# A change to a kernel

A Trainium2 kernel in Tile. Each change is traced through the code before it is run; then its result is given, and at the end why.

## The inputs

From the reference program:

~~~python
kernel_name = 'mk_decoder_postln_d4_seqx_r8_1b4884'
~~~

The reference program's inputs, by name, type and shape:

~~~text
x: float32 [128, 64, 128]
ctx_1024: float32 [128, 64, 128]
mask_BxS2_ik0: int32 [128, 64]
mask_Bx1xSxS2_bk0: bool [128, 1, 64, 64]
L0_attn_gate_w: float32 [128, 8]
L0_attn_gate_b: float32 [8]
L0_attn_w1: float32 [8, 128, 512]
L0_attn_b1: float32 [8, 512]
L0_attn_w2: float32 [8, 512, 128]
L0_attn_b2: float32 [8, 128]
L0_xattn_Wq: float32 [128, 128]
L0_xattn_bq: float32 [128]
L0_xattn_Wk: float32 [128, 128]
L0_xattn_bk: float32 [128]
L0_xattn_Wv: float32 [128, 128]
L0_xattn_bv: float32 [128]
L0_ffn_W1: float32 [512, 128]
L0_ffn_b1: float32 [512]
L0_ffn_W2: float32 [128, 512]
L0_ffn_b2: float32 [128]
L1_attn_Wq: float32 [128, 128]
L1_attn_Wk: float32 [128, 128]
L1_attn_Wv: float32 [128, 128]
L1_attn_Wo: float32 [128, 128]
L1_attn_lambda_q1: float32 [8]
L1_attn_lambda_k1: float32 [8]
L1_attn_lambda_q2: float32 [8]
L1_attn_lambda_k2: float32 [8]
L1_xattn_W_q: float32 [128, 128]
L1_xattn_W_k: float32 [128, 128]
L1_xattn_W_v: float32 [128, 128]
L1_xattn_b_v: float32 [128]
L1_xattn_W_o: float32 [128, 128]
L1_xattn_b_o: float32 [128]
L1_ffn_router_w: float32 [32, 128]
L1_ffn_router_b: float32 [32]
L1_ffn_weights1: float32 [32, 128, 32]
L1_ffn_bias1: float32 [32, 32]
L1_ffn_weights2: float32 [32, 32, 128]
L1_ffn_bias2: float32 [32, 128]
L2_attn_Wq: float32 [128, 128]
L2_attn_Wk: float32 [64, 128]
L2_attn_Wv: float32 [64, 128]
L2_attn_Wo: float32 [128, 128]
L2_attn_bo: float32 [128]
L2_xattn_q_w: float32 [128, 128]
L2_xattn_q_b: float32 [128]
L2_xattn_k_w: float32 [128, 128]
L2_xattn_k_b: float32 [128]
L2_xattn_v_w: float32 [128, 128]
L2_xattn_v_b: float32 [128]
L2_ffn_dw_kernel: float32 [128, 1, 3]
L2_ffn_dw_bias: float32 [128]
L2_ffn_pw_w: float32 [128, 128]
L2_ffn_pw_b: float32 [128]
L2_ffn_router_w: float32 [8, 128]
L2_ffn_router_b: float32 [8]
L2_ffn_expert_w: float32 [8, 128, 128]
L2_ffn_expert_b: float32 [8, 128]
L2_ffn_out_w: float32 [128, 128]
L2_ffn_out_b: float32 [128]
L2_ffn_norm_w: float32 [128]
L2_ffn_ff_down_w: float32 [32, 128]
L2_ffn_ff_down_b: float32 [32]
L2_ffn_ff_up_w: float32 [128, 32]
L2_ffn_ff_up_b: float32 [128]
L3_attn_W_qkva: float32 [384, 128]
L3_attn_gamma: float32 [128]
L3_xattn_Wq: float32 [128, 128]
L3_xattn_bq: float32 [128]
L3_xattn_Wk: float32 [128, 128]
L3_xattn_bk: float32 [128]
L3_xattn_Wv: float32 [128, 128]
L3_xattn_bv: float32 [128]
L3_xattn_Wo: float32 [128, 128]
L3_xattn_bo: float32 [128]
L3_ffn_wg: float32 [128, 8]
L3_ffn_W1: float32 [8, 128, 512]
L3_ffn_b1: float32 [8, 512]
L3_ffn_W2: float32 [8, 512, 128]
L3_ffn_b2: float32 [8, 128]
~~~

## The kernel

This version passes the check below. Parts that the changes do not touch are left out, as marked.

~~~python
import math
from contextlib import ExitStack, nullcontext
import numpy as np
import concourse.bass as bass
import concourse.tile as tile
from concourse import mybir
from concourse.masks import make_identity
from concourse._compat import with_exitstack
F32 = mybir.dt.float32
BF16 = mybir.dt.bfloat16
I32 = mybir.dt.int32
U8 = mybir.dt.uint8
AF = mybir.ActivationFunctionType
ALU = mybir.AluOpType
AX = mybir.AxisListType
PSUM = bass.MemoryType.PSUM
DRAM = bass.MemoryType.DRAM
P = 128
B, S, D = 128, 64, 128
NTOK = B * S
TPC = 4
CT = TPC * P
BPC = CT // S
NC = NTOK // CT
H, HD = 16, 8
FF, FK = 512, 4
E8, E32 = 8, 32
CAP = int(NTOK / E8 * 1.25) + 1
TMAX = 40
GR = 256
MOE_BATCHES = [range(0, 3), range(3, 8), range(8, 16)]
SWITCH_BATCHES = [range(0, 10), range(10, 16)]
LAMBDA_INIT = 0.8 - 0.6 * math.exp(-0.3 * 1)
LN_EPS = 1e-5
NEG = -1e30
SELBIG = float(2.0**100)
RSQRT_SEED = 1597463007.0
SPACES = {
# ... lines 39 to 42 left out
LAYER_WEIGHTS = ["l0x", "l0f", "l1a", "l1x", "l1f", "l2a", "l2x", "l2f", "l3a", "l3x"]
def _rope_tables():
    f32 = np.float32
    inv = (1.0 / 10000.0 ** (np.arange(0, HD, 2, dtype=f32) / f32(HD))).astype(f32)
    pos = np.arange(S, dtype=f32)
    freqs = np.repeat(pos[:, None] * inv[None, :], 2, axis=-1)
    sv = ((np.arange(0, HD, 2, dtype=f32) + f32(0.4 * HD)) / f32(1.4 * HD)).astype(f32)
    power = (pos - S // 2) / f32(512.0)
    sc = (sv[None, :] ** power[:, None]).astype(f32)
    sc = np.concatenate([sc, sc], axis=-1)
    c, s = np.cos(freqs), np.sin(freqs)
    rows = [np.tile(t.T, (H, 1)) for t in (c * sc, s * sc, c * (1.0 / sc), s * (1.0 / sc))]
    return np.stack(rows, 1).astype(f32)
def _constants():
# ... lines 57 to 61 left out
    hmask = (p[:, None] // HD % 4 == np.arange(4)[None]).astype(f32)
    vm2 = (par[:, None] == np.arange(2)[None]).astype(f32)
    rev8 = np.broadcast_to(E8 - np.arange(E8), (P, E8)).astype(f32)
    rev32 = np.broadcast_to(E32 - np.arange(E32), (P, E32)).astype(f32)
    iota = np.broadcast_to(np.arange(P), (P, P)).astype(f32)
    token = (P * np.arange(NTOK // P)[None] + p[:, None]).astype(f32)
    out["small"] = np.concatenate([hmask, vm2, rev8, rev32, iota, token], 1)
    g, r = p // 32, p % 32
    at = r[:, None] + 32 * np.arange(2)[None]
# ... lines 71 to 77 left out
    one = (r[:, None] == np.arange(32)[None]).astype(f32)
# ... lines 79 to 92 left out
_SMALL = {}
_o = 0
for _n, _w in (("hmask", 4), ("vm2", 2), ("rev8", 8), ("rev32", 32), ("iota", P), ("token", NTOK // P)):
    _SMALL[_n] = (_o, _o + _w)
    _o += _w
def _square(w):
    return w.reshape(P, -1, P)
def _tall(w):
    return w.reshape(-1, P, P).transpose(1, 0, 2)
_WEIGHTS = {
# ... lines 103 to 114 left out
    "l2f": lambda i: [
# ... lines 116 to 118 left out
        np.tile(i["L2_ffn_ff_up_w"].T, (4, 1))[:, None, :],
# ... lines 120 to 123 left out
_NBLOCKS = {"l0x": 3, "l0f": 8, "l1a": 6, "l1x": 4, "l1f": 16, "l2a": 4, "l2x": 3, "l2f": 11, "l3a": 3, "l3x": 4}
_COLS = [
# ... lines 126 to 135 left out
    ("downb", 1, lambda i: np.tile(i["L2_ffn_ff_down_b"], 4)[:, None]),
# ... lines 137 to 146 left out
_ROWS = [
# ... lines 148 to 161 left out
_ROW_WIDTH = {"gateb": 8, "l1frb": 32, "l2frb": 8, "lam": 32}
def _spans(names_widths):
    at, o = {}, 0
    for n, w in names_widths:
        at[n] = (o, o + w)
        o += w
    return at, o
_COL_AT, _NCOL = _spans([(n, w) for n, w, _ in _COLS])
_ROW_AT, _NROW = _spans([(n, _ROW_WIDTH.get(n, P)) for n, _ in _ROWS])
# ... lines 171 to 189 left out
def tile_decoder(ctx: ExitStack, tc: tile.TileContext, a, out):
    nc = tc.nc
    const = ctx.enter_context(tc.tile_pool(name="const", bufs=1))
    slots = ctx.enter_context(tc.tile_pool(name="slots", bufs=1))
    space = ctx.enter_context(tc.tile_pool(name="space", bufs=2))
    sm = ctx.enter_context(tc.tile_pool(name="sm", bufs=2))
    psA = ctx.enter_context(tc.tile_pool(name="psA", bufs=5, space=PSUM))
    psB = ctx.enter_context(tc.tile_pool(name="psB", bufs=3, space=PSUM))
    dram = ctx.enter_context(tc.tile_pool(name="dram", bufs=1, space=DRAM))
    mm = nc.tensor.matmul
    V, A, G = nc.vector, nc.scalar, nc.gpsimd
# ... lines 201 to 203 left out
    def resident(name, shape, src, eng=None):
        t = const.tile(shape, F32, tag=name, name=name)
        (eng or nc.sync).dma_start(out=t, in_=src)
        return t
    def work(tag, shape=(P, 512), name=None, dt=F32):
        width, bufs = SPACES[tag]
        t = space.tile([P, width], F32, tag=tag, name=name or tag, bufs=bufs)
        n = math.prod(shape[1:])
        t = t if dt == F32 else t.bitcast(dt)
        t = t[: shape[0], :n]
        if len(shape) > 2:
            ax = "abcd"[: len(shape) - 1]
            t = t.rearrange(f"p ({' '.join(ax)}) -> p {' '.join(ax)}", **dict(zip(ax[1:], shape[2:])))
        return t
    X = [const.tile([P, TPC, D], F32, tag=f"x{c}", name=f"x{c}") for c in range(NC)]
# ... lines 219 to 222 left out
    def slot(n, shape, name):
        return slots.tile(list(shape), F32, tag=f"slot{n}", name=name)
# ... lines 225 to 228 left out
    W = {}
    def load_weights(n):
        if 0 < n < 11:
            name = LAYER_WEIGHTS[n - 1]
            parts = []
            for o in range(0, _NBLOCKS[name], 8):
                k = min(8, _NBLOCKS[name] - o)
                parts.append(work("wts", (P, k, P), f"w_{name}{o}"))
                nc.sync.dma_start(out=parts[-1], in_=a["w_" + name][:, o : o + k, :])
            W[n] = parts[0] if len(parts) == 1 else parts
    def table(name, shape, src):
        t = work("tab", shape, name)
        nc.sync.dma_start(out=t, in_=src)
        return t
    def col(n):
        return cols[:, _COL_AT[n][0] : _COL_AT[n][1]]
    def row(n):
        return rows[:, _ROW_AT[n][0] : _ROW_AT[n][1]]
    def sc(n):
        return small[:, _SMALL[n][0] : _SMALL[n][1]]
    ident = const.tile([P, P], F32, tag="ident", name="ident")
    make_identity(nc, ident)
    def bank(name):
        return psB.tile([P, 512], F32, tag="m", name=name)
    def wide(name):
        return psA.tile([P, 512], F32, tag="s", name=name)
    def transposed(src, name, bias=None, scale=None, pad=False):
        ps = bank(f"{name}_ps")
        for t in range(TPC):
            nc.tensor.transpose(ps[:, t * P : (t + 1) * P], src[:, t, :], ident)
        dst = work(name)
        if bias is not None:
            A.activation(dst, ps, AF.Identity, bias=bias)
        elif scale is not None:
            A.activation(dst, ps, AF.Identity, scale=scale)
        else:
            A.copy(dst, ps)
        return dst
    def rsqrt(v, n, name):
        y = sm.tile([P, n], F32, tag=f"rsy{n}", name=f"{name}_y")
        u = sm.tile([P, n], F32, tag=f"rsu{n}", name=f"{name}_u", bufs=1)
        b = sm.tile([P, n], I32, tag=f"rsb{n}", name=f"{name}_b", bufs=1)
        V.tensor_single_scalar(b, v.bitcast(I32), 1, ALU.logical_shift_right)
        V.tensor_scalar(y.bitcast(I32), b, -1.0, RSQRT_SEED, ALU.mult, ALU.add)
        for _ in range(3):
            V.tensor_tensor(u, y, y, ALU.mult)
            V.scalar_tensor_tensor(u, u, -0.5, v, ALU.mult, ALU.mult)
            V.scalar_tensor_tensor(y, u, 1.5, y, ALU.add, ALU.mult)
        return y
    def ln_stats(r, v):
        st = sm.tile([P, TPC, 6], F32, tag="lnst", name="lnst")
        mv = sm.tile([P, TPC, 2], F32, tag="lnmv", name="lnmv")
        for t in range(TPC):
            V.bn_stats(st[:, t, :], r[:, t, :])
        for t in range(TPC):
            V.bn_aggr(mv[:, t, :], st[:, t, :])
        V.tensor_scalar(v, mv[:, :, 1], LN_EPS, None, ALU.add)
        return mv
    def ln_apply(c, r, mv, y, store=False, on_act=False):
        if on_act:
            s = sm.tile([P, TPC], F32, tag="lns", name="lns")
            V.scalar_tensor_tensor(s, mv[:, :, 0], -1.0, y, ALU.mult, ALU.mult)
        for t in range(TPC):
            if on_act:
                A.activation(X[c][:, t, :], r[:, t, :], AF.Identity, bias=s[:, t : t + 1], scale=y[:, t : t + 1])
            else:
                G.tensor_scalar(X[c][:, t, :], r[:, t, :], mv[:, t, 0:1], y[:, t : t + 1], ALU.subtract, ALU.mult)
        if store:
            nc.sync.dma_start(out=out_v[c], in_=X[c])
    def layernorm(c, r, store=False, on_act=False):
        v = sm.tile([P, TPC], F32, tag="lnv", name="lnv")
        mv = ln_stats(r, v)
        ln_apply(c, r, mv, rsqrt(v, TPC, "ln"), store, on_act)
    def with_bias(c, name):
        xb = work("r", (P, TPC, D), "xb")
        G.tensor_tensor(xb, X[c], row(name)[:, None, :].to_broadcast([P, TPC, D]), ALU.add)
        return xb
    def added(c, y, base=None):
        r = work("r", (P, TPC, D)) if base is None else base
        V.tensor_tensor(r, y.rearrange("p (t d) -> p t d", t=TPC), X[c] if base is None else base, ALU.add)
        return r
    def add_norm(c, y, base=None):
        layernorm(c, added(c, y, base))
    def pipelined(items, first, second):
        state = None
        for i in items:
            new = first(i)
            if state is not None:
                second(*state)
            state = (i, new)
        second(*state)
    def first_of(l, n, revn, shape, name, s=None, oh=None):
        m = sm.tile([P, TMAX, 1], F32, tag="fo_m", name=f"{name}_m")[:, : shape[1]]
        full = [*shape, n]
        V.tensor_reduce(m[:, :, 0], l, AX.X, ALU.max)
        if s is None:
            s = sm.tile(full, F32, tag=f"fo_s{shape[1]}_{n}", name=f"{name}_s")
            oh = sm.tile(full, F32, tag=f"fo_o{shape[1]}_{n}", name=f"{name}_o", bufs=4)
        V.tensor_tensor(s, l, m.to_broadcast(full), ALU.is_equal)
        V.tensor_tensor(s, s, sc(revn)[:, None, :].to_broadcast(full), ALU.mult)
        k = sm.tile([P, TMAX, 1], F32, tag="fo_k", name=f"{name}_k")[:, : shape[1]]
        V.tensor_reduce(k[:, :, 0], s, AX.X, ALU.max)
        V.tensor_tensor(oh, s, k.to_broadcast(full), ALU.is_equal)
        return oh, m
    def logits(srcT, w, n, bias, name, l=None):
        ps = bank(f"{name}_ps")
        for t in range(TPC):
            mm(ps[:, t * n : (t + 1) * n], srcT[:, t * P : (t + 1) * P], w, start=True, stop=True)
        if l is None:
            l = sm.tile([P, TPC, n], F32, tag=f"lg{n}", name=name)
        v = ps[:, : TPC * n].rearrange("p (t e) -> p t e", t=TPC)
        V.tensor_tensor(l, v, bias[:, None, :].to_broadcast([P, TPC, n]), ALU.add)
        return l
    def top2(R, n):
        full = [P, n, E8]
        l, s, o1, o2, w = (R[:, k] for k in range(5))
        _, m1 = first_of(l, E8, "rev8", [P, n], "t21", s, o1)
        V.scalar_tensor_tensor(l, o1, NEG, l, ALU.mult, ALU.add)
        _, m2 = first_of(l, E8, "rev8", [P, n], "t22", s, o2)
        d = sm.tile([P, n, 1], F32, tag="t2d", name="t2d")
        V.tensor_tensor(d, m1, m2, ALU.subtract)
        A.activation(d, d, AF.Tanh, scale=0.5)
        V.tensor_tensor(w, o1, o2, ALU.add)
        V.tensor_tensor(s, o1, o2, ALU.subtract)
        V.tensor_tensor(s, s, d.to_broadcast(full), ALU.mult)
        V.tensor_tensor(w, w, s, ALU.add)
        V.tensor_scalar(w, w, 0.5, None, ALU.mult)
        return w
    class Sorted:
        def __init__(s, which, top, batches, src, wg, bias, act, cap=None, store=False):
            s.which, s.top, s.batches, s.src, s.wg, s.bias, s.act, s.cap, s.store = which, top, batches, src, wg, bias, act, cap, store
            s.at, s.loaded, s.done, s.carry = {}, {}, set(), None
            s.rout = [dram.tile([s.count(b) * GR, D], F32, tag=f"{which}_rout{b}", name=f"{which}_rout{b}") for b in range(len(batches))]
            s.items = [(b, g) for b in range(len(batches)) for g in range(s.count(b))]
            s.n, s.last, s.yo_ins = 0, None, None
        def count(s, b):
            return (s.top * len(s.batches[b]) * CT + E8 * (GR - 1)) // GR
        def plan_steps(s, b):
            return 4 + len(s.batches[b]) * (1 + s.top)
        def plan(s, b):
            cs, K = s.batches[b], s.top
            T, G_ = len(cs) * TPC, s.count(b)
            full = [P, T, E8]
            per = 1024 // (T * E8)
            R = [work("tab", (P, per, T * E8), f"plan{n}") for n in range(2)]
            LG, sc_, o1, ahead, ts, x, *more = (R[k // per][:, k % per].rearrange("p (t e) -> p t e", t=T) for k in range(2 * per))
            o2, oh = more[:2] if K == 2 else (None, o1)
            def gate(i, xT):
                ps = bank("lg_ps")
                for t in range(TPC):
                    mm(ps[:, t * E8 : (t + 1) * E8], xT[:, t * P : (t + 1) * P], col(s.wg), start=True, stop=True)
                to, l = LG[:, i * TPC : (i + 1) * TPC], ps[:, : TPC * E8].rearrange("p (t e) -> p t e", t=TPC)
                if s.bias:
                    V.tensor_tensor(to, l, row(s.bias)[:, None, :].to_broadcast([P, TPC, E8]), ALU.add)
                else:
                    V.tensor_copy(to, l)
# ... lines 385 to 393 left out
            share = sm.tile([P, 2, TMAX], F32, tag=f"plw{b}", name="plw", bufs=1)[:, :K, :T]
            _, m1 = first_of(LG, E8, "rev8", [P, T], "p1", sc_, o1)
            if K == 2:
                V.scalar_tensor_tensor(LG, o1, NEG, LG, ALU.mult, ALU.add)
                _, m2 = first_of(LG, E8, "rev8", [P, T], "p2", sc_, o2)
                d = sm.tile([P, TMAX], F32, tag="pld", name="pld", bufs=1)[:, :T]
                V.tensor_tensor(d, m1[:, :, 0], m2[:, :, 0], ALU.subtract)
                A.activation(share[:, 0], d, AF.Sigmoid)
                A.activation(share[:, 1], d, AF.Sigmoid, scale=-1.0)
                V.tensor_tensor(oh, o1, o2, ALU.add)
            else:
                V.tensor_tensor(x, LG, m1.to_broadcast(full), ALU.subtract)
                A.activation(x, x, AF.Exp)
                V.tensor_reduce(share[:, 0], x, AX.X, ALU.add)
                V.reciprocal(share[:, 0], share[:, 0])
# ... lines 409 to 418 left out
            n = sm.tile([P, 3, E8], F32, tag="pln", name="pln")
            ni = sm.tile([P, E8], I32, tag="plni", name="plni")
# ... lines 421 to 424 left out
            V.tensor_tensor_scan(n[:, 1], ones[:, :E8], n[:, 0], 0.0, ALU.mult, ALU.add)
            V.tensor_tensor(n[:, 2], n[:, 1], n[:, 0], ALU.subtract)
            V.tensor_scalar(n[:, 2], n[:, 2], float(GR), None, ALU.mult)
            if s.cap:
                carry = sm.tile([P, E8], F32, tag="plr", name="plr")
                if s.carry is None:
                    V.tensor_copy(carry, ahead[:, T - 1, :])
                else:
                    V.tensor_tensor(carry, ahead[:, T - 1, :], s.carry, ALU.add)
            V.tensor_tensor(ahead, ahead, ts, ALU.subtract)
            V.tensor_tensor(ahead, ahead, inn[:, : T * E8].rearrange("p (t e) -> p t e", t=T), ALU.add)
            pos = sm.tile([P, 2, TMAX], F32, tag="plp", name="plp", bufs=1)[:, :K, :T]
# ... lines 437 to 446 left out
            where = sm.tile([P, 2, TMAX], I32, tag=f"pli{b}", name="pli", bufs=1)[:, :K, :T]
# ... lines 448 to 451 left out
            hl = sm.tile([P, 2, 2, TMAX], I32, tag="plhi", name="plhi", bufs=1)[:, :, :K, :T]
            hf = sm.tile([P, 2, 2, TMAX], F32, tag="plhf", name="plhf", bufs=1)[:, :, :K, :T]
# ... lines 454 to 457 left out
            V.tensor_tensor(
                cmp, n[:, 1][:, None, :].to_broadcast([P, G_, E8]), sc("iota")[:, :G_, None].to_broadcast([P, G_, E8]), ALU.is_le
            )
            gf = sm.tile([P, 40], F32, tag="plg", name="plg", bufs=1)[:, :G_]
            whose = sm.tile([P, 40], I32, tag=f"plh{b}", name="plh", bufs=1)[:, :G_]
# ... lines 463 to 467 left out
            tf = sm.tile([P, 80], F32, tag="pltf", name="pltf", bufs=1)[:, :nb]
            def place(one, first):
                ps = bank("tok_ps")[:, :nb]
                for t in range(TPC):
                    mm(ps, one[:, t, 0, :], one[:, t, 1, :nb], start=(t == 0), stop=(t == TPC - 1))
                if first:
                    V.tensor_copy(tf, ps)
                else:
                    V.tensor_tensor(tf, tf, ps, ALU.add)
            behind = None
            for i in range(len(cs)):
                for k in range(K):
                    one = work("wts", (P, TPC, 2, P), "one")
                    for t in range(TPC):
                        n_ = i * TPC + t
                        V.tensor_scalar(one[:, t, 0, :], sc("iota"), hf[:, 1, k, n_ : n_ + 1], None, ALU.is_equal)
                        tok = sc("token")[:, s.first(b) + n_ : s.first(b) + n_ + 1]
                        V.tensor_scalar(one[:, t, 1, :nb], sc("iota")[:, :nb], hf[:, 0, k, n_ : n_ + 1], tok, ALU.is_equal, ALU.mult)
                    if behind is not None:
                        place(behind, (i, k) == (0, 1) or (K == 1 and i == 1))
# ... lines 488 to 490 left out
            tokens = sm.tile([P, 80], I32, tag=f"plt{b}", name="plt", bufs=1)[:, :nb]
# ... lines 492 to 494 left out
        def first(s, b):
            return s.batches[b][0] * TPC if s.src is not None and len(s.src) == 1 else 0
# ... lines 497 to 517 left out
        def hidden(s, n):
# ... lines 519 to 525 left out
            for k in range(0, FK, 2):
                ps = wide("h_ps")
                for j in range(2):
                    mm(ps[:, j * GR : (j + 1) * GR], w1[:, (k + j) * P : (k + j + 1) * P], ebT, start=True, stop=True)
                for j in range(2):
                    s.act_ins = A.activation(hT[:, k + j, :], ps[:, j * GR : (j + 1) * GR], s.act, bias=v[:, k + j : k + j + 1])
            return hT
        def output(s, n, hT):
            b, g = s.items[n]
            _, w2, v, _ = s.loaded.pop(n)
            y = bank("y")
            for i in range(2):
                for k in range(FK):
                    mm(y[:, i * P : (i + 1) * P], hT[:, k, i * P : (i + 1) * P], w2[:, k, :], start=(k == 0), stop=(k == FK - 1))
            yo = work("o", (P, 2, D), "yo")
            s.yo_ins = V.tensor_tensor(yo, y[:, :GR].rearrange("p (i d) -> p i d", i=2), v[:, FK:][:, None, :].to_broadcast([P, 2, D]), ALU.add)
            nc.sync.dma_start(out=s.rout[b][g * GR : (g + 1) * GR, :].rearrange("(i p) d -> p i d", p=P), in_=yo)
        def finish(s, b):
            where, share, _, _ = s.at[b]
            K, rows_ = s.top, s.count(b) * GR
            for i, c in enumerate(s.batches[b]):
# ... lines 547 to 562 left out
                v = sm.tile([P, TPC], F32, tag="lnv", name="lnv")
# ... lines 564 to 567 left out
                s.done.add(c)
                yield
        def all_groups(s):
            nb = len(s.batches)
            for n in range(2):
                s.fetch(n)
            for b in range(nb):
                aside = []
                if b + 1 < nb:
                    aside.append([s.plan(b + 1), s.plan_steps(b + 1), 0])
                if b > 0:
                    aside.append([s.finish(b - 1), (TPC + 3) * len(s.batches[b - 1]), 0])
                total = s.count(b)
                for g in range(total):
                    if s.n + 2 < len(s.items):
                        s.fetch(s.n + 2)
                    hT = s.hidden(s.n)
                    if s.last:
                        s.output(*s.last)
                    s.last = (s.n, hT)
                    s.n += 1
                    with ExitStack() as behind:
                        for i in (s.gather, s.act_ins, s.yo_ins):
                            behind.enter_context(tc.issue_after(i.ins) if i else nullcontext())
                        for x in aside:
                            while x[2] < -(-x[1] * (g + 1) * 12 // (total * 11)):
                                next(x[0], None)
                                x[2] += 1
                for x in aside:
                    for _ in x[0]:
                        pass
            s.output(*s.last)
    moe = Sorted("l0", 2, MOE_BATCHES, [a["x"]], "gatew", "gateb", AF.Gelu_apprx_tanh)
    moe_end = moe.finish(len(MOE_BATCHES) - 1)
    def moe_top2():
        for _ in moe.plan(0):
            pass
        moe.all_groups()
    def moe_done(c):
        for _ in range(TPC + 3):
            next(moe_end, None)
        while c not in moe.done:
            next(moe_end)
    CTX = [None] * NC
    def load_context():
        for g in range(0, NC, 8):
            t = work("h", (P, 8 * TPC, D), "cin")
            for c in range(8):
                nc.sync.dma_start(out=t[:, c * TPC : (c + 1) * TPC, :], in_=c_in[g + c])
            for c in range(8):
                ps = bank("ctx_ps")
                for k in range(TPC):
                    nc.tensor.transpose(ps[:, k * P : (k + 1) * P], t[:, c * TPC + k, :], ident)
                CTX[g + c] = slot(g + c, (P, 512), f"ctx{g + c}")
                (A.copy if c % 2 else V.tensor_copy)(CTX[g + c], ps)
    def projected(w, srcT, name, bias=None):
        ps = bank(f"{name}_ps")
        mm(ps, w, srcT, start=True, stop=True)
        t = work(name)
        if bias is None:
            A.copy(t, ps)
        else:
            A.activation(t, ps, AF.Identity, bias=bias)
        return t
    def xattn_single():
        w = W[1]
        scale = 1.0 / math.sqrt(D)
        def scores(c):
            moe_done(c)
            xT = transposed(X[c], "xT")
            qT = projected(w[:, 0, :], xT, "qT", col("l0xbq"))
            kT = projected(w[:, 1, :], CTX[c], "kT", col("l0xbk"))
            xb = with_bias(c, "l0xbv")
            s = psA.tile([P, TPC, S], F32, tag="s", name="s1_ps")
            for p in range(TPC):
                for j in range(2):
                    b = slice((2 * p + j) * S, (2 * p + j + 1) * S)
                    mm(s[j * S : (j + 1) * S, p, :], qT[:, b], kT[:, b], start=True, stop=True)
            v = bank("v1_ps")
            for f in range(2):
                for j in range(2):
                    for i in range(2):
                        b = 4 * f + 2 * i + j
                        mm(v[i * S : (i + 1) * S, (2 * f + j) * D : (2 * f + j + 1) * D], CTX[c][:, b * S : (b + 1) * S], w[:, 2, :], start=True, stop=True)
            vz = work("e", (P, 4, 2, D), "vz")
            for i in range(2):
                V.tensor_scalar(vz[:, :, i, :], v.rearrange("p (n d) -> p n d", n=4), sc("vm2")[:, i : i + 1], None, ALU.mult)
            m = sm.tile([P, TPC, 1], F32, tag="m1", name="m1")
            V.tensor_reduce(m[:, :, 0], s, AX.X, ALU.max)
            e = work("tmp", (P, TPC, S), "e1")
            V.tensor_tensor(e, s, m.to_broadcast([P, TPC, S]), ALU.subtract)
            A.activation(e, e, AF.Exp, scale=scale)
            den = sm.tile([P, TPC], F32, tag="den1", name="den1")
            V.tensor_reduce(den, e, AX.X, ALU.add)
            V.reciprocal(den, den)
            return e, vz, den, xb
        def values(c, state):
            e, vz, den, xb = state
            ps = bank("p1_ps")
            for f in range(2):
                nc.tensor.transpose(ps[:, f * P : (f + 1) * P], e[:, 2 * f : 2 * f + 2, :].rearrange("p n k -> p (n k)"), ident)
            pT = work("t1", (P, 2, P), "p1T")
            A.copy(pT, ps[:, : 2 * P].rearrange("p (f q) -> p f q", f=2))
            y = bank("y")
            for f in range(2):
                for j in range(2):
                    mm(
                        y[j * S : (j + 1) * S, f * 256 : (f + 1) * 256],
                        pT[:, f, j * S : (j + 1) * S],
                        vz[:, 2 * f + j].rearrange("p i d -> p (i d)"),
                        start=True, stop=True,
                    )
            for t in range(TPC):
                V.scalar_tensor_tensor(xb[:, t, :], y[:, t * P : (t + 1) * P], den[:, t : t + 1], xb[:, t, :], ALU.mult, ALU.add)
            layernorm(c, xb, on_act=True)
        pipelined(range(NC), scores, values)
    def ffn_ternary():
        w = W[2]
        wt = work("tab", (P, 2, FK, P), "tern")
        for n in range(2):
            src = w[:, 4 * n : 4 * n + 4, :].rearrange("p k m -> p (k m)")
            t = work("tmp", (P, 512), "absw")
            s = sm.tile([P, 1], F32, tag="terns", name="terns")
            A.activation(t, src, AF.Abs)
            V.tensor_reduce(s, t, AX.X, ALU.add)
            ps = bank("tern_ps")
            mm(ps[:, 0:1], sq[:, 2, :], s, start=True, stop=True)
            V.tensor_scalar(s, ps[:, 0:1], 1.0 / (D * FF), 1e-8, ALU.mult, ALU.max)
            V.reciprocal(s, s)
            df = wt[:, n].rearrange("p k m -> p (k m)")
            V.tensor_scalar(df, src, s, None, ALU.mult)
            V.tensor_scalar(df, df, -1.0, 1.0, ALU.max, ALU.min)
            V.tensor_scalar(df, df, 12582912.0, None, ALU.add)
            V.tensor_scalar(df, df, 12582912.0, None, ALU.subtract)
            V.tensor_tensor(df, df, src, ALU.subtract)
            V.tensor_tensor(df, df, src, ALU.add)
        def hidden(c):
            xT = transposed(X[c], "xT")
            xb = with_bias(c, "l0fb2")
            hT = work("h", (P, FK, 512), "hT")
            for k in range(0, FK, 2):
                ps = [wide("h_ps") for _ in range(2)]
                for j in range(2):
                    mm(ps[j], wt[:, 0, k + j, :], xT, start=True, stop=True)
                for j in range(2):
                    A.activation(hT[:, k + j, :], ps[j], AF.Gelu, bias=col("l0fb1")[:, k + j : k + j + 1])
            return hT, xb
        def output(c, state):
            hT, xb = state
            y = bank("y")
            for t in range(TPC):
                for k in range(FK):
                    mm(y[:, t * P : (t + 1) * P], hT[:, k, t * P : (t + 1) * P], wt[:, 1, k, :], start=(k == 0), stop=(k == FK - 1))
            add_norm(c, y, xb)
        pipelined(range(NC), hidden, output)
    half = const.tile([P, 816], BF16, tag="half", name="half")
# ... lines 724 to 727 left out
    identh = const.tile([P, P], BF16, tag="identh", name="identh")
    V.tensor_copy(identh, ident)
    VX = [const.tile([P, BPC * 8 * 34], F32, tag=f"vx{n}", name=f"vx{n}") for n in range(2)]
    def rows32(t, g):
        return t[32 * g : 32 * g + 32]
    def mha(prepare, wv, finish, mask=None, diff=False):
        dh = 16 if diff else 8
        wide_v = 2 * dh + 2
        scale = 1.0 / math.sqrt(HD)
        st = {}
        vxs = [v[:, : BPC * 8 * wide_v].rearrange("p (b n w) -> p b n w", b=BPC, n=8) for v in VX]
        for v in vxs:
            G.memset(v, 0.0)
            for i in range(2):
                G.tensor_copy(v[:, :, :, 2 * dh + i], sc("vm2")[:, i : i + 1, None].to_broadcast([P, BPC, 8]))
        def expanded(x, n, eb):
            for h in range(4):
                mine = sc("hmask")[:, h : h + 1]
                dst = eb[:, n, h, :]
                if h < 2:
                    A.activation(dst, x, AF.Identity, scale=mine)
                else:
                    (G if h == 2 else V).tensor_scalar(dst, x, mine, None, ALU.mult)
        def load(c):
            st[c] = {}
            st[c]["steps"] = prepare(c, st[c])
        def project(c):
            s = st[c]
            s["eb"] = work("h", (P, 2, 4, 512), "eb")
            for n in range(2):
                x = s["steps"](n)
                s["qk"[n]] = x
                expanded(x, n, s["eb"])
        def project_v(c):
# ... lines 762 to 772 left out
            for n, v in enumerate(ps):
                for i in range(2):
                    q = slice(i * S, (i + 1) * S)
                    dst, src_ = vx[q, n * nb : (n + 1) * nb, :, i * dh : (i + 1) * dh], v[q].rearrange("p (b n d) -> p b n d", b=nb, n=8)
                    if diff and i:
                        A.activation(dst, src_, AF.Identity, scale=nlam[q])
                    else:
                        A.copy(dst, src_)
        def scores(c, hf):
            s = st[c]
            if hf == 0:
                s["m"] = sm.tile([P, 4, TPC, 4], F32, tag="m64", name="m64")
            ps = [wide(f"s{g}_ps") for g in range(4)]
            more = mask is not None
            for u in range(2):
                for j in range(2):
                    b = slice((4 * hf + 2 * u + j) * S, (4 * hf + 2 * u + j + 1) * S)
                    for g in range(4):
                        mm(
# ... lines 792 to 803 left out
        def split_maxima(c):
            s = st[c]
            m = s["m"].rearrange("p g t h -> p g (t h)")
            hl = s["hl"] = sm.tile([P, 4, 2, 16], BF16, tag="hl", name="hl")
            V.tensor_copy(hl[:, :, 0, :], m)
            V.tensor_tensor(hl[:, :, 1, :], m, hl[:, :, 0, :], ALU.subtract)
        def maxima(c):
            s = st[c]
            ps = bank("mT_ps").bitcast(BF16)[:, :P]
            nc.tensor.transpose(ps, s["hl"].rearrange("p g n t -> p (g n t)"), identh)
            s["mT"] = sm.tile([P, P], BF16, tag="mT", name="mT")
            return V.tensor_copy(s["mT"], ps).ins
        def weights(c, hf):
            s = st[c]
            ps = [wide(f"t{g}_ps") for g in range(4)]
            for u in range(2):
                for j in range(2):
                    b = slice((4 * hf + 2 * u + j) * S, (4 * hf + 2 * u + j + 1) * S)
                    for i in range(2):
                        for g in range(4):
# ... lines 824 to 841 left out
            for g in range(4):
                A.activation(e[:, g, :], ps[g], AF.Exp, scale=scale)
            s["e"] = s.get("e", []) + [e]
        def values(c, hf):
            s = st[c]
            if hf == 0:
                s["o"] = work("o", (P, TPC, D))
                s["tmp"] = work("ye", (P, 2, 8, 2, 16), "dtmp") if diff else None
            e, o, vx = s["e"][hf], s["o"], vxs[c % 2]
            ev = e.rearrange("p g (u a j q) -> p g u a j q", u=2, a=2, j=2)
            n_t = 1 if diff else 2
            for u0 in range(0, 2, n_t):
                ps = bank("av_ps")
                av = ps[:, : n_t * 8 * wide_v].rearrange("p (n w) -> p n w", w=wide_v)
                for u in range(u0, u0 + n_t):
                    for n in range(8):
                        for j in range(2):
                            mm(
                                av[j * S : (j + 1) * S, 8 * (u - u0) + n, :], ev[:, n // 2, u, n % 2, j, :],
                                vx[:, 2 * (2 * hf + u) + j, n, :], start=True, stop=True,
                            )
                rc = sm.tile([P, 8 * n_t, 2], F32, tag=f"rc{n_t}", name="rc")
                V.reciprocal(rc, av[:, :, 2 * dh :])
                src = av[:, :, : 2 * dh].rearrange("p n (i d) -> p n i d", i=2)
                t = 2 * hf + u0
                if diff:
                    d = s["tmp"][:, u0]
                    V.tensor_tensor(d, src, rc[:, :, :, None].to_broadcast([P, 8, 2, dh]), ALU.mult)
                    G.tensor_tensor(o[:, t, :].rearrange("p (n d) -> p n d", n=8), d[:, :, 0, :], d[:, :, 1, :], ALU.add)
                else:
                    dst = o[:, t : t + 2, :].rearrange("p t (n i d) -> p (t n) i d", n=8, i=2)
                    V.tensor_tensor(dst, src, rc[:, :, :, None].to_broadcast([P, 16, 2, dh]), ALU.mult)
        nlam = lam_neg() if diff else None
        on, late = range(NC), ()
# ... lines 876 to 904 left out
        for _ in late:
            pass
    def out_projected(c, o, wo, bv=None, base=None, after=None):
        oT = transposed(o, "oT", bias=bv)
        xb = base() if base else None
        yield
        y = bank("y")
        for t in range(TPC):
            mm(y[:, t * P : (t + 1) * P], oT[:, t * P : (t + 1) * P], wo, start=True, stop=True)
        r = added(c, y, xb)
        yield
        layernorm(c, r)
        if after:
            after(c)
    def lam_neg():
        t = sm.tile([P, 2, HD], F32, tag="lamt", name="lamt")
        s = const.tile([P, 2], F32, tag="lams", name="lams")
        l = row("lam").rearrange("p (s n d) -> p s n d", s=2, n=2)
        V.tensor_tensor(t, l[:, 0], l[:, 1], ALU.mult)
        V.tensor_reduce(s, t, AX.X, ALU.add)
        A.activation(s, s, AF.Exp)
        n = const.tile([P, 1], F32, tag="nlam", name="nlam")
        V.tensor_tensor(n, s[:, 1:2], s[:, 0:1], ALU.subtract)
        V.tensor_scalar(n, n, -LAMBDA_INIT, None, ALU.add)
        return n
    def attn_diff():
# ... lines 931 to 936 left out
        def rotated(xT, n):
            name = "qk"[n] + "T"
            full = [P, BPC, S]
            t = []
            for k, wk in enumerate((w[:, n, :], rot[:, n, :])):
                ps = bank(f"{name}_ps{k}")
                mm(ps, wk, xT, start=True, stop=True)
                d = work("tmp" if k else name, full, f"{name}{k}")
                V.tensor_tensor(d, ps.rearrange("p (b s) -> p b s", b=BPC), rope[:, 2 * n + k, None, :].to_broadcast(full), ALU.mult)
                t.append(d)
            G.tensor_tensor(t[0], t[0], t[1], ALU.add)
            return t[0].rearrange("p b s -> p (b s)")
        def prepare(c, s):
            xT = s["src"] = transposed(X[c], "xT")
            return lambda n: rotated(xT, n)
        rs = {}
        def finish(c, s_):
# ... lines 954 to 956 left out
            v = sm.tile([P, TPC * 9], F32, tag="ms36", name="ms36")
# ... lines 958 to 975 left out
    def cross(w, bq, bk):
        def prepare(c, s):
            xT = transposed(X[c], "xT")
            s["src"] = CTX[c]
            return lambda n: (
                projected(w[:, 1, :], CTX[c], "kT", None if bk is None else col(bk)) if n
                else projected(w[:, 0, :], xT, "qT", None if bq is None else col(bq))
            )
        return prepare
    def everywhere(keys, other=False):
        def add(c, hf, s, t):
            for h in range(2):
                rows = idh[:, h, :]
                for x in range(2):
                    for g in range(4):
                        q = slice(x * S, (x + 1) * S)
                        if s:
                            k = rows32(keys, g)[:, h]
# ... lines 994 to 1005 left out
    def xattn_causal():
        w = W[4]
        mha(
            cross(w, None, None), w[:, 2, :],
            lambda c, s: out_projected(c, s["o"], w[:, 3, :], bv=col("l1xbv"), base=lambda: with_bias(c, "l1xbo")),
            mask=everywhere(half[:, 128:256].rearrange("p (n h k) -> p n h k", n=2, h=1)),
        )
    def attn_alibi():
        w = W[6]
        def prepare(c, s):
            xT = s["src"] = transposed(X[c], "xT")
            return lambda n: projected(w[:, n, :], xT, "qk"[n] + "T")
        mha(
            prepare, w[:, 2, :],
            lambda c, s: out_projected(c, s["o"], w[:, 3, :], base=lambda: with_bias(c, "l2abo")),
            mask=everywhere(half[:, 256:768].rearrange("p (n h k) -> p n h k", n=2, h=4), other=True),
        )
# ... lines 1023 to 1028 left out
        one = work("tab", (P, 32, S // 2), "oneb").bitcast(BF16).rearrange("p a b -> p (a b)").rearrange("p (r k) -> p r k", r=32)
# ... lines 1030 to 1049 left out
        def finish(c, s):
            r = with_bias(c, "l2xbv")
            G.tensor_tensor(r, s["o"], r, ALU.add)
            yield
            yield
            layernorm(c, r)
# ... lines 1056 to 1061 left out
        def prepare(c, s):
            m = work("t1", (P, BPC, 2, S // 4), "mu").bitcast(U8).rearrange("p b n k -> p (b n k)").rearrange("p (b n k) -> p b n k", b=BPC, n=2)
            for g in range(4):
                nc.sync.dma_start(out=m[32 * g : 32 * g + 32], in_=rows_of[c])
            then = begin(c, s)
            def step(n):
                if n == 0:
                    f = work("ye", (P, BPC, 2, S // 2), "mf").bitcast(BF16).rearrange("p b n k -> p (b n k)")
                    f = store[c] = f.rearrange("p (b n k) -> p b n k", b=BPC, n=2)
                    V.tensor_scalar(f, m, 0.0, NEG, ALU.is_equal, ALU.mult)
                return then(n)
            return step
# ... lines 1074 to 1099 left out
    def ffn_routed():
# ... lines 1101 to 1108 left out
        def choose(c):
            xT = transposed(X[c], "xT")
            full = (P, TPC, E32)
            l = logits(xT, col("l1fr"), E32, row("l1frb"), "lg32", work("t1", full, "lg32"))
            oh, _ = first_of(l, E32, "rev32", [P, TPC], "rt", work("tmp", full, "rt_s"), work("o", full, "rt_o"))
            o = work("oT", (P, TPC, 4, E32), "oh4")
            V.tensor_copy(o, oh[:, :, None, :].to_broadcast([P, TPC, 4, E32]))
            st[c] = xT, o
        def spread(c):
            xT, o = st[c]
            ps = bank("oh_ps")
            for t in range(TPC):
                nc.tensor.transpose(ps[:, t * P : (t + 1) * P], o[:, t].rearrange("p g e -> p (g e)"), ident)
            ohT = work("qT", name="ohT")
            A.copy(ohT, ps)
            ohm = work("kT", name="ohm", dt=BF16)
            V.tensor_scalar(ohm, ps, -1.0, None, ALU.add)
            st[c] = xT, ohT, ohm
        def hidden(c):
            xT, _, ohm = st[c]
            hT = work("h", (P, 8, 512), "hT8")
            for n in range(2):
                ps = [wide("h_ps") for _ in range(4)]
                for j in range(4):
                    mm(ps[j], w[0][:, 4 * n + j, :], xT, start=True, stop=False)
                for j in range(4):
                    mm(ps[j], rows32(sel, j)[:, n, :], rows32(ohm, j), start=False, stop=True)
                for j in range(4):
                    k = 4 * n + j
                    A.activation(hT[:, k, :], ps[j], AF.Relu, bias=col("l1fb1")[:, k : k + 1])
            return hT
        def output(c, hT):
            ohT = st.pop(c)[1]
            y = bank("y")
            for t in range(TPC):
                q = slice(t * P, (t + 1) * P)
                for k in range(8):
                    mm(y[:, q], hT[:, k, q], w[1][:, k, :], start=(k == 0), stop=False)
                mm(y[:, q], ohT[:E32, q], b2[:E32], start=False, stop=True)
            r = work("r", (P, TPC, D))
            rf = r.rearrange("p t d -> p (t d)")
            V.scalar_tensor_tensor(rf, y, 0.0, X[c].rearrange("p t d -> p (t d)"), ALU.max, ALU.add)
            layernorm(c, r)
# ... lines 1152 to 1160 left out
    def ffn_conv():
# ... lines 1162 to 1164 left out
        S_ = [dict() for _ in range(turns)]
# ... lines 1166 to 1169 left out
        for k in range(3):
            A.activation(wk[:, k, :], w[0][:, 0, :], AF.Identity, scale=col("dw")[:, k : k + 1])
        ps = bank("pb_ps")
        mm(ps[:, 0:1], w[0][:, 0, :], col("dwb"), start=True, stop=True)
        pb = sm.tile([P, 1], F32, tag="pb", name="pb", bufs=1)
# ... lines 1175 to 1181 left out
        rows3 = sm.tile([P, 3], F32, tag="rows3", name="rows3", bufs=1)
        V.tensor_tensor(rows3, ident[:, 0:3], ident[:, 32:35], ALU.add)
        for k in range(3):
# ... lines 1185 to 1189 left out
            if k < 2:
                V.tensor_tensor(b32, b32, part, ALU.subtract)
        def begin(i):
            s = S_[i]
            xp = []
            for n in pair:
# ... lines 1196 to 1199 left out
                G.memset(x[:, :, 0:2], 0.0)
                A.copy(x[:, :, 2:], ps.rearrange("p (b s) -> p b s", b=BPC))
                xp.append(x)
                yield
            box = work("h", (P, 8, 512), "box")
            s["x1T"], s["sum"], s["sumT"] = ([box[:, 2 * k + n] for n in pair] for k in range(3))
            for n in pair:
# ... lines 1207 to 1209 left out
                u = box[:, 6 + n].rearrange("p (b s) -> p b s", b=BPC)
                A.activation(u, ps.rearrange("p (b s) -> p b s", b=BPC), AF.Silu, bias=pb)
                G.tensor_tensor(s["x1T"][n].rearrange("p (b s) -> p b s", b=BPC), xp[n][:, :, 2:], u, ALU.add)
                yield
            R = work("t1", (P, 5, 2 * TPC, E8), "route")
# ... lines 1215 to 1220 left out
        def units(i, n, t):
            s = S_[i]
            y = ring[count[0] % 4]
            count[0] += 1
            ps = [wide("ye_ps") for _ in range(2)]
            for k in range(2):
                for e in range(4):
# ... lines 1228 to 1237 left out
        def end(i):
            s = S_[i]
            for n in pair:
                ps = bank("sT_ps")
                for t in range(TPC):
                    nc.tensor.transpose(ps[:, t * P : (t + 1) * P], s["sum"][n][:, t * P : (t + 1) * P], ident)
                A.copy(s["sumT"][n], ps)
                yield
            v = sm.tile([P, 2, 2, TPC], F32, tag="cv", name="cv")
            acc = []
            for n in pair:
                z = bank("z")
                for t in range(TPC):
                    q = slice(t * P, (t + 1) * P)
                    mm(z[:, q], s["x1T"][n][:, q], ident, start=True, stop=False)
                    mm(z[:, q], s["sumT"][n][:, q], w[1][:, 1, :], start=False, stop=True)
# ... lines 1254 to 1276 left out
            g = work("xT", (64, 512), "g32")
            A.activation(g, ps[:64, :], AF.Gelu, bias=col("downb")[:64])
            yield
            us = [bank("u") for _ in pair]
            for t in range(TPC):
                q = slice(t * P, (t + 1) * P)
                for n in pair:
                    mm(us[n][:, q], rows32(g, n)[:, q], rows32(w[1], n)[:, 2, :], start=True, stop=True)
# ... lines 1285 to 1288 left out
        def norm(v, i, s):
            if s is None:
                G.memset(v[:, 1], 1.0)
            else:
                mv = [ln_stats(s["r"][n], v[:, 1, n]) for n in pair]
            y = rsqrt(v.rearrange("p a n t -> p (a n t)"), 4 * TPC, "rms").rearrange("p (a n t) -> p a n t", a=2, n=2)
            if s is not None:
                for n in pair:
                    ln_apply(2 * i + n, s["r"][n], mv[n], y[:, 1, n])
            return y
        def take(it, n=1):
            for _ in range(n):
                next(it, None)
# ... lines 1302 to 1329 left out
        for _ in end(turns - 1):
            pass
        v = sm.tile([P, 2, 2, TPC], F32, tag="cv", name="cv")
# ... lines 1333 to 1335 left out
    def attn_scan():
        w = W[9]
        xs, hs, rs = {}, {}, {}
        def project(c):
            xT = transposed(xs.pop(c), "xT", scale=col("gamma"))
            q = bank("q_ps")
            mm(q, w[:, 0, :], xT, start=True, stop=True)
# ... lines 1343 to 1351 left out
        def recalled(c):
            h = hs.pop(c)
            y = bank("y")
            for t in range(TPC):
                q = slice(t * P, (t + 1) * P)
                nc.tensor.transpose(y[:, q], h[:, q], ident)
            r = rs[c] = work("r", (P, TPC, D))
            V.tensor_tensor(r, y.rearrange("p (t d) -> p t d", t=TPC), X[c], ALU.add)
        def squares(c):
            s = xs[c] = work("tmp", (P, TPC, D), "sq")
            A.activation(s, X[c], AF.Square)
        squares(0)
        for i in range(NC + 3):
            v = sm.tile([P, 2, TPC], F32, tag="lnv2", name="lnv2")
# ... lines 1366 to 1390 left out
    XD = [dram.tile([len(cs) * CT, D], F32, tag=f"xd{b}", name=f"xd{b}") for b, cs in enumerate(SWITCH_BATCHES)]
    switch = Sorted("l3", 1, SWITCH_BATCHES, XD, "wg", None, AF.Gelu, cap=CAP, store=True)
    switch_begin = switch.plan(0)
    def kept(c):
        for b, cs in enumerate(SWITCH_BATCHES):
            if c in cs:
                dst = XD[b][(c - cs[0]) * CT : (c - cs[0] + 1) * CT, :].rearrange("(t p) d -> p t d", p=P)
                nc.sync.dma_start(out=dst, in_=X[c])
        for _ in range(0 if c < 2 else 1 if c - 2 in SWITCH_BATCHES[0] else 4):
            next(switch_begin, None)
    def ffn_switch():
        for _ in switch_begin:
            pass
        switch.all_groups()
        for _ in switch.finish(len(SWITCH_BATCHES) - 1):
            pass
# ... lines 1407 to 1417 left out
def kernel(**inputs):
# ... lines 1419 to 1422 left out
    aps = {
        n[3:-5]: nc.dram_tensor(n, v.shape, mybir.dt.from_np(v.dtype), kind="ExternalInput").ap() for n, v in arrays.items()
    }
    out = nc.dram_tensor("out_0_dram", (NTOK, D), F32, kind="ExternalOutput").ap()
# ... lines 1427 to 1431 left out
~~~

## The check

Each version is built for the chip and then run in the instruction-level simulator with its race detector on. The run must end, and the outputs must be finite and agree with the reference within bounds. A version can fail by a data race, a semaphore race, a deadlock, NaN or inf, wrong values, a read of memory that it has not written, or a refusal by the build. The simulator fills memory that was never written with NaN and refuses most reads of bytes that still belong to an earlier tile. Tile gives a tile its slot at its first write; tiles of one tag take their slots in the order in which the code first writes them, while other ready work may be reordered; a deadlock over slots is found when the kernel is built.

## Change 1, to the kernel above

~~~diff
--- before.py
+++ after.py
@@ -604,7 +604,7 @@
             pass
         moe.all_groups()
     def moe_done(c):
-        for _ in range(TPC + 3):
+        for _ in range(TPC + 1):
             next(moe_end, None)
         while c not in moe.done:
             next(moe_end)
@@ -649,36 +649,36 @@
                     for i in range(2):
                         b = 4 * f + 2 * i + j
                         mm(v[i * S : (i + 1) * S, (2 * f + j) * D : (2 * f + j + 1) * D], CTX[c][:, b * S : (b + 1) * S], w[:, 2, :], start=True, stop=True)
-            vz = work("e", (P, 4, 2, D), "vz")
-            for i in range(2):
-                V.tensor_scalar(vz[:, :, i, :], v.rearrange("p (n d) -> p n d", n=4), sc("vm2")[:, i : i + 1], None, ALU.mult)
+            vs = work("e", (P, 4, D), "v1")
+            A.copy(vs, v.rearrange("p (n d) -> p n d", n=4))
             m = sm.tile([P, TPC, 1], F32, tag="m1", name="m1")
             V.tensor_reduce(m[:, :, 0], s, AX.X, ALU.max)
+            V.tensor_scalar(m, m, -scale, None, ALU.mult)
             e = work("tmp", (P, TPC, S), "e1")
-            V.tensor_tensor(e, s, m.to_broadcast([P, TPC, S]), ALU.subtract)
-            A.activation(e, e, AF.Exp, scale=scale)
+            for p in range(TPC):
+                A.activation(e[:, p, :], s[:, p, :], AF.Exp, scale=scale, bias=m[:, p, :])
             den = sm.tile([P, TPC], F32, tag="den1", name="den1")
             V.tensor_reduce(den, e, AX.X, ALU.add)
             V.reciprocal(den, den)
-            return e, vz, den, xb
+            return e, vs, den, xb
         def values(c, state):
-            e, vz, den, xb = state
+            e, vs, den, xb = state
             ps = bank("p1_ps")
             for f in range(2):
                 nc.tensor.transpose(ps[:, f * P : (f + 1) * P], e[:, 2 * f : 2 * f + 2, :].rearrange("p n k -> p (n k)"), ident)
             pT = work("t1", (P, 2, P), "p1T")
             A.copy(pT, ps[:, : 2 * P].rearrange("p (f q) -> p f q", f=2))
-            y = bank("y")
+            y = wide("y0"), wide("y1")
             for f in range(2):
                 for j in range(2):
-                    mm(
-                        y[j * S : (j + 1) * S, f * 256 : (f + 1) * 256],
-                        pT[:, f, j * S : (j + 1) * S],
-                        vz[:, 2 * f + j].rearrange("p i d -> p (i d)"),
-                        start=True, stop=True,
-                    )
+                    for i in range(2):
+                        half_ = slice(i * S, (i + 1) * S)
+                        mm(
+                            y[i][j * S : (j + 1) * S, f * D : (f + 1) * D],
+                            pT[half_, f, j * S : (j + 1) * S], vs[half_, 2 * f + j, :], start=True, stop=True,
+                        )
             for t in range(TPC):
-                V.scalar_tensor_tensor(xb[:, t, :], y[:, t * P : (t + 1) * P], den[:, t : t + 1], xb[:, t, :], ALU.mult, ALU.add)
+                V.scalar_tensor_tensor(xb[:, t, :], y[t % 2][:, t // 2 * D : (t // 2 + 1) * D], den[:, t : t + 1], xb[:, t, :], ALU.mult, ALU.add)
             layernorm(c, xb, on_act=True)
         pipelined(range(NC), scores, values)
     def ffn_ternary():
~~~

### Trace

1. The hunks.
- `moe_done`: the eager steps of `moe_end` drop from `TPC + 3` = 7 to `TPC + 1` = 5.
- `scores`: `vz` [P,4,2,D] (tag "e", two VectorE masks by `vm2`) becomes `vs` [P,4,D], filled by one `A.copy` from PSUM tile `v` (psB, tag "m").
- `scores`: `m` (tag "m1") is scaled in place by `-scale`. The subtract and the single Exp become four activations reading PSUM tile `s` (psA, tag "s") with `bias=m[:, p, :]`.
- `values`: `y` moves from one `bank("y")` to two `wide` tiles (psA, tag "s", bufs=5). Four K=128, N=256 matmuls become eight K=64, N=128 matmuls on partition halves.
- `values`: the evacuation reads `y[t % 2][:, t // 2 * D : ...]`.

2. Does `moe_done` let `scores(c)` read `X[c]` too early? `while c not in moe.done: next(moe_end)` still runs the generator until chunk c is finished. The last batch is `range(8, 16)`; the budget used elsewhere, `(TPC + 3) * len(...)`, would give it 56 steps. At 5 steps per call, `scores(0)` to `scores(8)` give 45 steps, about six chunks (8 to 13). After `scores(11)` the count is 60, above 56, and `next(moe_end, None)` tolerates exhaustion. The bare `next` runs only while c is missing, so it stops at the `yield` after `s.done.add(c)`. The body of `finish` is partly left out; only its interleaving with attention shifts. Data order is held by the `while` line.

3. Does that shift hold slots in a cycle? In `scores`, `moe_done(c)` comes first, at a time when the state of chunk c−1 holds `e`, `vs`, `den` and `xb` (tag "r"). The generator may now pause at other yields holding its own tiles. With 7 steps it paused at one fixed phase per chunk; with 5 it pauses at 5, 10, 15, … modulo 7, that is at every phase. The printed tile of `finish` is `v` with tag "lnv" (bufs=2), which `layernorm(c, xb, on_act=True)` also takes. If the generator pauses holding one "lnv" slot, `layernorm` takes the other. The next call advances the generator 5 steps before the next `layernorm`. Whether that releases its slot depends on lines 547 to 567, and `SPACES` is also left out. Even if it is still held, each `layernorm` frees its own slot with no dependence on the generator's later steps, so "lnv" has no cycle. The risk on other tags stays open and unproven.

4. Layout of `v` and `vs`. The matmul writes `v[i*S:(i+1)*S, (2f+j)*D...]` with batch `b = 4f + 2i + j`. So `vs[half i, 2f+j, :]` holds the values of batch 4f+2i+j, with keys on partitions. All 128 partitions × 512 columns are written by eight matmuls, so `A.copy` reads nothing unwritten. `vs` needs 512 floats where `vz` needed 1024 in the same tag, so it fits. `vz` was a 0/1-masked copy; the mask now comes from slicing K.

5. Layout of `pT`. `s[j half, p, :]` holds batch 2p+j, queries on partitions. The transpose of `e[:, 2f:2f+2, :]` puts (n, key) on partitions with p = 2f+n, and (j, query) on columns. `pT[half_ i, f, j half]` is therefore keys × queries of batch 2(2f+i)+j = 4f+2i+j, the same batch as in step 4.
- f=0, j=0, i=0: batch 0 goes to `y[0][0:64, 0:128]`.
- f=0, j=1, i=1: batch 3 goes to `y[1][64:128, 0:128]`.
- f=1, j=1, i=1: batch 7 goes to `y[1][64:128, 128:256]`.

Token tile t = 2f+i holds batches 2t and 2t+1 on its halves. The read `y[t % 2]` at column block `t // 2` gives i = t%2, f = t//2. For t=3 that is `y[1][:, 128:256]`, batches 6 and 7. `den[:, t]` has p = t. The indices agree, and only columns 0:256 of each tile are read, all written.

6. Are the half-partition matmuls legal? `lhsT` and `rhs` both start at partition 64·i, and the output starts at 64·j. The Trainium skill, "TensorE: Matmul & The Clock Gate", states that the tile position follows the operand and output start partitions at 0/32/64/96. Both conditions hold.

7. Do two row tiles write one bank? The Trainium skill, "PSUM — Partial Sum Buffer", warns that TensorE writes from different row tiles of one tiling mode into one bank and quadrant collide. Here row tile i writes only `y[i]`, and `wide("y0"), wide("y1")` are two live tiles in separate banks. Within `y[i]` the four matmuls share one row tile and differ in column tile (disjoint partitions) or in columns. The neighbours on TensorE, the transposes before and the next `transposed` after, write psB banks. A psA slot is reused only after its earlier tile is released.

8. Written-bits. Every matmul has `start=True, stop=True`. The f=1 matmul clears the bits of the bank on its quadrants but not the data of f=0, and nothing accumulates, so the f=0 block survives until VectorE reads it.

9. psA slots. The code order is s(0), s(1), y0(0), y1(0), s(2), y0(1), y1(1), …, over five slots. `s(c)` is released after the fourth Exp, which needs nothing from `values(c)` or `values(c-1)`. `y(c)` is released after the four `scalar_tensor_tensor` lines. At most s(c+1), y0(c) and y1(c) must live together, 3 of 5. psB loses one user per chunk.

10. Softmax. The new form is exp(scale·s + bias) with bias = −scale·max, equal to exp(scale·(s − max)) up to fp32 rounding. The exponent stays near or below zero, so there is no overflow, and `den` is about 1 or more. `m[:, p, :]` is a [128,1] fp32 SBUF operand, which the Trainium skill, "ScalarE: Activation LUTs", allows as bias. `m` is written by the reduce and then by the in-place multiply, and Tile orders both before the activations. The four activations cover all of `e[:, 0:4, :]` before `tensor_reduce(den, e, ...)`.

11. Two engines on one bank? VectorE reads `s` in `tensor_reduce(m...)` and ScalarE reads it afterwards. ScalarE depends on `m`, which depends on that reduce, so the reads cannot overlap. `v` now has ScalarE as its only reader. The removed VectorE lines carried waits only on `v`, `s` and `e`, and each has a replacement producer. `scalar_tensor_tensor` has one PSUM tensor input, an SBUF pointer scalar and one SBUF tensor, all from partition 0.

12. Weighing. No step reached a certain fault. The riskiest new access is the pair of K=64 matmuls from row tiles 0 and 64, closed by `y = wide("y0"), wide("y1")` with `y[i]` indexed by the row half. A slot deadlock from the new pause points of `moe_end` (step 3) is possible but rests on unprinted lines. The version is expected to build, run and agree with the reference.

Verdict before the run: it passes the check (chance of passing: 85 in 100).

### Result

The version passed the check. It also gave the right result on a Trainium2 chip.

## Why change 1 passed

A near version failed with a data race:

~~~text
PsumBankConflict: PSUM bank conflict (core 0): PE WRITE(y_5636) and the earlier PE WRITE(y_5636) both use PSUM bank 5, partitions 0-31, and nothing orders them: the earlier instruction is PE instruction #1563 and engine PE is only synchronized with PE instructions through #1554. PSUM collision: two Tensor Engine matmuls from different row tiles (stationary operands at SBUF partitions 0 and 64, tiling mode 64x64) write the same PSUM bank quadrant (partitions 0-63 and 0-63) without ordering. The PE array runs different row tiles of one tiling mode concurrently; on trn2 this is NRT error 1004 (PSUM_COLLISION) at 4 or more fp32 columns per matmul and silently wrong sums at 1-2 columns.
[cut]
~~~

From that version to this one:

~~~diff
--- before.py
+++ after.py
@@ -669,5 +669,5 @@
             pT = work("t1", (P, 2, P), "p1T")
             A.copy(pT, ps[:, : 2 * P].rearrange("p (f q) -> p f q", f=2))
-            y = bank("y")
+            y = wide("y0"), wide("y1")
             for f in range(2):
                 for j in range(2):
@@ -675,9 +675,9 @@
                         half_ = slice(i * S, (i + 1) * S)
                         mm(
-                            y[j * S : (j + 1) * S, (2 * f + i) * D : (2 * f + i + 1) * D],
+                            y[i][j * S : (j + 1) * S, f * D : (f + 1) * D],
                             pT[half_, f, j * S : (j + 1) * S], vs[half_, 2 * f + j, :], start=True, stop=True,
                         )
             for t in range(TPC):
-                V.scalar_tensor_tensor(xb[:, t, :], y[:, t * P : (t + 1) * P], den[:, t : t + 1], xb[:, t, :], ALU.mult, ALU.add)
+                V.scalar_tensor_tensor(xb[:, t, :], y[t % 2][:, t // 2 * D : (t // 2 + 1) * D], den[:, t : t + 1], xb[:, t, :], ALU.mult, ALU.add)
             layernorm(c, xb, on_act=True)
         pipelined(range(NC), scores, values)
~~~

The place most open to a fault is the new inner loop over `i` in `values`. Its matmuls take `pT[half_, ...]` and `vs[half_, ...]` from partition 0 or 64, so they run as two row tiles. For one `j`, both write the same output partitions, `j * S : (j + 1) * S`.

The deciding rule is in the message and in the page cited in step 7: TensorE writes from different row tiles of one tiling mode must not share a bank quadrant without ordering, even at disjoint columns.

The near version kept `y = bank("y")` and separated the row tiles only by column, `(2 * f + i) * D`. The message reports two PE writes to `y_5636` in bank 5, with stationary operands at partitions 0 and 64 and outputs on partitions 0-63. Outputs on partitions 0-63 mean j=0, and stationary operands at 0 and 64 mean one matmul with i=0 and one with i=1. At 128 columns each, the message puts this at error 1004 on trn2 (near version on a chip: not run).

`y = wide("y0"), wide("y1")` with `y[i]` gives each row tile its own bank, and `y[t % 2][:, t // 2 * D : ...]` reads tile t = 2f+i back. The original kernel also had `y = bank("y")`, but its matmuls used all 128 partitions, with `vz` masked by `vm2`, so only one row tile wrote the bank.

The trace in hindsight. One clause of step 11 is false: the removed VectorE lines did not wait only on `v`, `s` and `e`, since the subtract also read `m` and the masks read `sc("vm2")` and wrote `vz`; this does not touch the verdict. Step 7 decided it: it tied `y[i]` to the row half, which is the fault the near version shows. Step 5 confirmed the read-back indices. Steps 2 and 3 rested on left-out lines: the body of `finish` and `SPACES`, with 7 steps per chunk inferred from the `(TPC + 3) * len(...)` budget. The build and run settle the doubt of step 3: the new pause points of `moe_end` cause no slot deadlock. The chip run settles that the half-partition matmuls of step 6 and the bias form of step 10 give right values.

To carry over. When a change splits a 128-partition matmul into matmuls whose operands start at different partitions (0 and 64), check that each row tile writes its own PSUM tile. Disjoint columns of one bank do not keep them apart when their output partitions overlap.
